# A change to a kernel

A Trainium2 kernel in raw Bass. Each change is traced through the code before it is run; then its result is given, and at the end why.

## The inputs

From the reference program:

~~~python
kernel_name = 'mk_flamingo_gated_d2_seqx_r4_4ac92a'
~~~

The reference program's inputs, by name, type and shape:

~~~text
x: float32 [8, 256, 256]
ctx_1024: float32 [8, 120, 256]
mask_Bx1xS2_bk0: bool [8, 1, 120]
mask_SxS2_fk0: float32 [256, 120]
mask_BxS2_bf0: bool [8, 120]
g_xattn: float32 [2]
g_ffn: float32 [2]
L0_xattn_Wq: float32 [256, 256]
L0_xattn_bq: float32 [256]
L0_xattn_Wk: float32 [256, 256]
L0_xattn_bk: float32 [256]
L0_xattn_Wv: float32 [256, 256]
L0_xattn_bv: float32 [256]
L0_xattn_Wo: float32 [256, 256]
L0_xattn_bo: float32 [256]
L0_ffn_Wq: float32 [16, 64, 256]
L0_ffn_Wk: float32 [16, 64, 256]
L0_ffn_Wv: float32 [8, 64, 256]
L0_ffn_Ws: float32 [16, 8, 256]
L0_ffn_Wd: float32 [16, 8, 256]
L0_ffn_Wo: float32 [8, 256, 64]
L1_xattn_W_q: float32 [256, 256]
L1_xattn_b_q: float32 [256]
L1_xattn_W_k: float32 [256, 256]
L1_xattn_b_k: float32 [256]
L1_xattn_W_v: float32 [256, 256]
L1_xattn_b_v: float32 [256]
L1_xattn_W_o: float32 [256, 256]
L1_xattn_b_o: float32 [256]
L1_ffn_Wg: float32 [256, 12]
L1_ffn_Wup: float32 [12, 256, 1024]
L1_ffn_bup: float32 [12, 1024]
L1_ffn_Wdown: float32 [12, 1024, 256]
L1_ffn_bdown: float32 [12, 256]
~~~

## The kernel

This version passes the check below. Parts that the changes do not touch are left out, as marked.

~~~python
from contextlib import ExitStack
import numpy as np
import concourse.bass as bass
from concourse import mybir
from concourse.alu_op_type import AluOpType as ALU
ACT = mybir.ActivationFunctionType
AX_X = mybir.AxisListType.X
F32 = mybir.dt.float32
F16 = mybir.dt.float16
BF16 = mybir.dt.bfloat16
I32 = mybir.dt.int32
U8 = mybir.dt.uint8
P = 128
# ... lines 14 to 21 left out
B, SQ, D = 8, 256, 256
SK = 120
H = 16
DK = D // H
DH = 64
# ... lines 27 to 29 left out
TPB = SQ // P
C = D // P
class Chain:
    def __init__(self, eng, sem, per=0, turn=0):
        self.eng, self.sem, self.base, self.per, self.n = eng, sem, turn * per, per, 0
# ... lines 35 to 42 left out
def bcast(ap, n):
    return ap.unsqueeze(2).to_broadcast([ap.shape[0], ap.shape[1], n])
def bcast_mid(ap, n):
    return ap.unsqueeze(1).to_broadcast([ap.shape[0], n, ap.shape[1]])
def matmul3(pe, out, terms):
    last = None
    for n, (lhs, rhs) in enumerate(terms):
        pe.matmul(out, lhs[0], rhs[0], start=(n == 0), stop=False)
        pe.matmul(out, lhs[0], rhs[1], start=False, stop=False)
        last = pe.matmul(out, lhs[1], rhs[0], start=False, stop=(n == len(terms) - 1))
    return last
# ... lines 54 to 65 left out
    one = bass.ds(tile, 1)
# ... lines 67 to 78 left out
def setup_stage(nc, a, s):
    with ExitStack() as ctx:
        sb = lambda name, shape, dt=F32: ctx.enter_context(nc.sbuf_tensor(name, shape, dt))
# ... lines 82 to 88 left out
        rows = sb("bias_rows", [8, P])
# ... lines 90 to 92 left out
        ps = ctx.enter_context(nc.psum_tensor("setup_psum", [P, SETUP_BANKS + 1, 512], F32))
# ... lines 94 to 114 left out
        for half in range(2):
# ... lines 116 to 152 left out
        def _(pool):
# ... lines 154 to 164 left out
            for n, k in enumerate(("L0_xattn_bq", "L0_xattn_bk", "L1_xattn_b_q", "L1_xattn_b_k")):
                pool.dma_start(rows[2 * n:2 * n + 2, :], b2(k)).then_inc(small_loaded, 16)
            row = lambda k: a[k].rearrange("(o n) -> o n", o=1)
            for n, k in enumerate(("L0_xattn_bv", "L1_xattn_b_v")):
                pool.dma_start(s.bv[:, n, :], row(k).partition_broadcast(P)).then_inc(small_loaded, 16)
            for n, k in enumerate(("L0_xattn_bo", "L1_xattn_b_o")):
                pool.dma_start(s.bo[:, n, :], row(k).partition_broadcast(P)).then_inc(small_loaded, 16)
            pool.dma_start(gates[:, 0:2], row("g_xattn").partition_broadcast(P)).then_inc(small_loaded, 16)
            pool.dma_start(gates[:, 2:4], row("g_ffn").partition_broadcast(P)).then_inc(small_loaded, 16)
# ... lines 174 to 239 left out
def run_slots(eng, slot, drains):
# ... lines 241 to 262 left out
def xattn_stage(nc, a, s, layer):
    t = f"x{layer}_"
    w = (s.w0, s.w1)[layer]
    with ExitStack() as ctx:
        sb = lambda name, shape, dt=F32: ctx.enter_context(nc.sbuf_tensor(t + name, shape, dt))
        sem = lambda name: ctx.enter_context(nc.semaphore(t + name))
        two = lambda name, shape, dt=F32: [sb(f"{name}{i}", shape, dt) for i in range(2)]
# ... lines 270 to 281 left out
        keep = two("keep", [P, SK])
        live = two("live", [P, 1])
        mx = two("mx", [P, HG])
        pr = two("pr", [P, HG, SK])
        pt = two("pt", [SK, 2, HG, P], F16)
# ... lines 287 to 290 left out
        ps = ctx.enter_context(nc.psum_tensor(t + "ps", [P, 8, 512], F32))
        front, back = ps[:, 0, :], ps[:, 1, :]
        S = lambda u: ps[:, 2 + u % 2, 0:HG * SK].rearrange("p (h k) -> p h k", h=HG)
# ... lines 294 to 298 left out
        front_ready = sem("front_ready")
# ... lines 300 to 318 left out
        def earlier(b, u, lag, do):
            if u >= lag and b < B:
                do(b, u - lag)
            elif u < lag and b >= 1:
# ... lines 323 to 346 left out
        def _(act):
            def evacuate(b, j):
                par = b % 2
                act.wait_ge(front_ready, XA_FRONT * b + j + 1)
                if j == XN_T:
                    ins = act.activation(xt[par][:, 0].rearrange("p c q -> p (c q)"), front, ACT.Copy, scale=SPLIT)
                elif j == CTX_T:
                    ins = act.activation(ct[par][:, 0].rearrange("p c k -> p (c k)"), front[:, 0:C * SK], ACT.Copy, scale=SPLIT)
                elif j == Q_T:
                    for to in (qf[par], qt[par][:, 0]):
                        for m in range(C):
                            ins = act.activation(to[:, m, :], front[:, m * SQ:(m + 1) * SQ], ACT.Identity,
                                                 bias=s.bqk[:, 4 * layer + m:4 * layer + m + 1], scale=UNSPLIT)
                else:
                    for m in range(C):
                        ins = act.activation(kf[par][:, m, :], front[:, m * SK:(m + 1) * SK], ACT.Identity,
# ... lines 363 to 407 left out
        def _(pe):
            pair = lambda ap, c, lo, n: tuple(ap[:, hl, c, lo:lo + n] for hl in range(2))
            def project(b, j):
                par = b % 2
                pe.wait_ge(front_done, XA_FRONT * b + j + 1)
                if j == XN_T:
                    pe.wait_ge(xn_ready, b + 1)
                    for c in range(C):
                        for ti in range(TPB):
                            last = pe.transpose(front[:, c * SQ + ti * P:c * SQ + (ti + 1) * P],
                                                xn[par][:, ti, c * P:(c + 1) * P], s.ident[:])
                elif j == CTX_T:
                    pe.wait_ge(loaded[par], 32 * (b // 2 + 1))
                    for c in range(C):
                        last = pe.transpose(front[:, c * SK:(c + 1) * SK], c_in[par][:, c * P:(c + 1) * P],
                                            s.ident[0:SK, 0:SK])
                elif j == V_:
                    last = matmul3(pe, front[0:SK, 0:D], [(pair(ct[par], c, 0, SK), pair(w[2], c, 0, D)) for c in range(C)])
                else:
                    wj, src, n = (w[0], xt[par], SQ) if j == Q_T else (w[1], ct[par], SK)
                    for m in range(C):
                        last = matmul3(pe, front[:, m * n:(m + 1) * n],
                                       [(pair(wj, c, m * P, P), pair(src, c, 0, n)) for c in range(C)])
                last.then_inc(front_ready, 1)
            def score(b, u):
# ... lines 433 to 439 left out
                rows = slice(ROWS32 * r, ROWS32 * r + ROWS32)
# ... lines 441 to 446 left out
                for m in range(C):
                    for n, (ql, kl) in enumerate(((0, 0), (0, 1), (1, 0))):
                        last = pe.matmul(S(u)[:, 2 * m:2 * m + 2, :], qt[par][rows, ql, m, ti * P:ti * P + P],
                                         km[par][rows, kl, m, :, :], start=False, stop=(m == C - 1 and n == 2))
# ... lines 451 to 459 left out
            def times_v(b, u):
# ... lines 461 to 466 left out
                for h, head in enumerate(heads(u)):
                    last = matmul3(pe, O(ti)[:, head, :],
                                   [(tuple(pt[u % 2][:, hl, h, :] for hl in range(2)),
                                     tuple(va[b % 2][:, hl, head, :] for hl in range(2)))])
# ... lines 471 to 478 left out
            def back_product(b, ti):
                pe.wait_ge(back_done, BACK * b + 2 * ti + 1)
                for hl in range(2):
                    pe.matmul(back[:, 0:D], s.e16[:], s.bo16[:, layer, hl, :], start=(hl == 0), stop=False)
                for c in range(C):
                    for n, (cl, wl) in enumerate(((0, 0), (0, 1), (1, 0))):
# ... lines 485 to 492 left out
            for b in range(B + 1):
                for u in range(XA_UNITS):
# ... lines 495 to 509 left out
                    elif b < B - 1 and u + 2 >= XA_UNITS:
                        score(b + 1, u + 2 - XA_UNITS)
        @block.vector
        def _(dve):
# ... lines 514 to 523 left out
            def masks(b):
# ... lines 525 to 527 left out
                if layer == 1:
                    chain(dve.tensor_scalar(keep[par][:], m_in[par][:], -1.0, 1.0, ALU.mult, ALU.add))
                dve.wait_ge(mask_ready, b + 1)
            def find_live(b):
                par = b % 2
                if layer == 0:
                    chain(dve.tensor_reduce(live[par][:], mb[par][:], AX_X, ALU.min))
                    chain(dve.tensor_scalar(live[par][:], live[par][:], -1.0, 1.0, ALU.mult, ALU.add))
            def evacuate(b, j):
# ... lines 537 to 539 left out
                if j == XN_T:
                    dve.scalar_tensor_tensor(xt[par][:, 1].rearrange("p c q -> p (c q)"), front, SPLIT,
                                             xt[par][:, 0].rearrange("p c q -> p (c q)"),
                                             ALU.mult, ALU.subtract).then_inc(front_done, 1)
                elif j == CTX_T:
                    dve.scalar_tensor_tensor(ct[par][:, 1].rearrange("p c k -> p (c k)"), front[:, 0:C * SK], SPLIT,
# ... lines 546 to 548 left out
                elif j == Q_T:
                    dve.tensor_tensor(qt[par][:, 1], qf[par][:], qt[par][:, 0], ALU.subtract).then_inc(front_done, 1)
                elif j == K_T:
# ... lines 552 to 555 left out
                else:
                    dve.wait_ge(front_ready, XA_FRONT * b + V_ + 1)
                    if b >= 2:
                        dve.wait_ge(pv_done, XA_UNITS * (b - 1))
                    chain(dve.scalar_tensor_tensor(vf[par][:], front[0:SK, 0:D], 1.0 / SPLIT, s.bv[0:SK, layer, :],
                                                   ALU.mult, ALU.add))
# ... lines 562 to 574 left out
            def normalise(b, ti):
# ... lines 576 to 581 left out
                dve.tensor_tensor(cn[:, ti, :].rearrange("p (h d) -> p h d", h=H), O(ti)[:, :, 0:DK],
                                  bcast(rs[:, ti, :], DK), ALU.mult).then_inc(o_done, 1)
# ... lines 584 to 587 left out
            def update(b, ti):
                j, tile = BACK * b + 2 * ti + 1, TPB * b + ti
                dve.wait_ge(back_ready, j + 1)
                dve.scalar_tensor_tensor(s.x[:, tile, :], back[:, 0:D], s.tgu[:, layer:layer + 1], s.x[:, tile, :],
                                         ALU.mult, ALU.add).then_inc(back_done, 1)
# ... lines 593 to 625 left out
F_XN, F_GATES, F_PV, F_Q, F_K, F_MIXV = "xn", "gates", "pv", "q", "k", "v"
FF_ORDER = ((F_XN, 0), (F_GATES, 0), (F_PV, 0), (F_PV, 1), (F_Q, 0), (F_K, 0), (F_Q, 1), (F_K, 1), (F_Q, 2), (F_K, 2),
            (F_Q, 3), (F_MIXV, 0), (F_MIXV, 1), (F_MIXV, 2), (F_MIXV, 3), (F_K, 3))
FF_FRONT = len(FF_ORDER)
FF_AT = {what: j for j, what in enumerate(FF_ORDER)}
# ... lines 631 to 633 left out
LOW_KINDS = (F_PV, F_Q, F_K, F_MIXV)
def bank_uses():
# ... lines 636 to 645 left out
    return {use: n for n, use in enumerate(uses)}
USE = bank_uses()
ORDER = list(USE)
HIGHS = [use for use in USE if use[1][0] != F_OUT]
HIGH = {use: n for n, use in enumerate(HIGHS)}
LOW = {use: n for n, use in enumerate(use for use in USE if use[1][0] in LOW_KINDS)}
LOWS = len([what for what in FF_ORDER if what[0] in LOW_KINDS])
GROUPS = 16
TG = SQ // GROUPS
# ... lines 655 to 661 stand in the diff
def ffn_stage(nc, a, s):
    t = "f_"
    pv_d = nc.dram_tensor("expert_values", (SQ, E0, 2 * DH), F16).ap()
    mix_d = nc.dram_tensor("value_mix", (SQ, E0, 2 * H), F16).ap()
    v_d = nc.dram_tensor("head_values", (SQ, H, 2 * VW), F16).ap()
    at_d = nc.dram_tensor("head_outputs", (SQ, H, 2 * DH), F16).ap()
    mask_d = [nc.dram_tensor(f"output_mask{i}", (SQ, H, 2 * E0), F16).ap() for i in range(2)]
    with ExitStack() as ctx:
        sb = lambda name, shape, dt=F32: ctx.enter_context(nc.sbuf_tensor(t + name, shape, dt))
        sem = lambda name: ctx.enter_context(nc.semaphore(t + name))
        two = lambda name, shape, dt=F32: [sb(f"{name}{i}", shape, dt) for i in range(2)]
        xn = sb("xn", [P, TPB, D])
        xt = two("xt", [P, 2, C, SQ], F16)
        qt = two("qt", [P, 2, H // 2, SQ], F16)
        kt = two("kt", [P, 2, H // 2, SQ], F16)
        g = sb("g", [P, TPB * GATES, E0])
        hit = sb("hit", [P, TPB * GATES, E0], F16)
        sel = sb("sel", [P, TPB, 2, H, E0], F16)
        top, top_rank = sb("top", [P, TPB * GATES]), sb("top_rank", [P, TPB * GATES], F16)
# ... lines 681 to 692 stand in the diff
        pr = two("pr", [P, TPB, SQ])
        pt = two("pt", [P, 2, TPB, TPB, P], F16)
        rs = two("rs", [P, 2 * TPB])
        at = sb("at", [P, TPB, H8, 2, DH])
        at_row = sb("at_row", [P, TPB, H, 2 * DH], F16)
        at_in_t = sb("at_in_t", [P, GROUPS, 2, 2 * DH], F16)
        mask_row = sb("mask_row", [P, TPB, H8, 2, E0, 2], F16)
        mask_in_t = sb("mask_in_t", [P, GROUPS * 2 * E0, 2], F16)
        spread_z = sb("spread_z", [P, GROUPS, 2, E0, TG], F16)
        zt = sb("zt", [P, 2, E0 // 2, P], F16)
        ps = ctx.enter_context(nc.psum_tensor(t + "ps", [P, 8, 512], F32))
        bank = lambda use: ps[:, USE[use] % 2, :]
        S = lambda h: ps[:, 2 + h % 2, :].rearrange("p (t k) -> p t k", t=TPB)
        PT = lambda h: ps[:, 4 + h % 2, :]
        O = lambda h: ps[:, 6 + (h // 2) % 2, 0:4 * VW].rearrange("p (h t d) -> p h t d", h=2, t=TPB)
        xn_ready = sem("xn_ready")
        front_ready = sem("front_ready")
# ... lines 710 to 717 left out
        v_out, v_in = [sem(f"v_out{i}") for i in range(TPB)], [sem(f"v_in{i}") for i in range(TPB)]
        at_out, at_in = [sem(f"at_out{i}") for i in range(TPB)], [sem(f"at_in{i}") for i in range(TPB)]
        v_spread, z_spread = sem("v_spread"), sem("z_spread")
# ... lines 721 to 732 left out
        def earlier(b, h, lag, do):
            if h >= lag and b < B:
                do(b, h - lag)
            elif h < lag and b >= 1:
                do(b - 1, h - lag + H)
        def parts_of(use):
            b, (what, r) = use
            if what == F_PV:
                return pv_row[:, r, :, 0:DH], pv_row[:, r, :, DH:2 * DH], 1.0 / SPLIT
            if what == F_Q:
# ... lines 743 to 749 stand in the diff
            def mask_back(b, par):
                sp.wait_ge(mask_out, 16 * (b + 1))
                if b >= 1:
                    sp.wait_ge(z_spread, TPB * b)
                sp.dma_start(mask_in_t[:].rearrange("p (g c) d -> p g (c d)", g=GROUPS),
                             mask_d[par].rearrange("(g t) (h x) c -> (t h) g (x c)", t=TG, x=2)).then_inc(mask_in, 16)
# ... lines 756 to 760 left out
            def values_back(b):
                sp.wait_ge(pv_out, 16 * (b + 1))
                if b >= 1:
                    sp.wait_ge(front_ready, USE[b - 1, (F_MIXV, 3)] + 1)
                sp.dma_start(pv_in_t[:], pv_d.rearrange("(g t) e c -> (t e) g c", t=TG)).then_inc(pv_in, 16)
# ... lines 766 to 769 left out
                sp.dma_start(mix_d.rearrange("(i p) e c -> p i (e c)", p=P),
                             mix_row[:].rearrange("p i e l h -> p i (e l h)")).then_inc(mix_out, 16)
                if b >= 2:
                    sp.wait_ge(mask_in, 16 * (b - 1))
                sp.dma_start(mask_d[par].rearrange("(i p) h c -> p i (h c)", p=P),
                             mask_row[:].rearrange("p i h x e d -> p i (h x e d)")).then_inc(mask_out, 16)
# ... lines 776 to 782 stand in the diff
                tiles = slice(ti * GT, ti * GT + GT)
# ... lines 784 to 791 stand in the diff
                sp.dma_start(vh[par][:, ti].rearrange("p h c -> p (h c)"),
                             v_d[ti * P:ti * P + P].rearrange("p h c -> p (h c)")).then_inc(v_in[ti], 16)
            def heads_out(b, ti):
                sp.wait_ge(at_rows, TPB * b + ti + 1)
                if b >= 1:
                    sp.wait_ge(at_in[ti], 16 * b)
                sp.dma_start(at_d[ti * P:ti * P + P].rearrange("p h c -> p (h c)"),
                             at_row[:, ti].rearrange("p h c -> p (h c)")).then_inc(at_out[ti], 16)
            def heads_back(b, ti):
                tiles = slice(ti * GT, ti * GT + GT)
                sp.wait_ge(at_out[ti], 16 * (b + 1))
                if b >= 1:
                    sp.wait_ge(front_ready, USE[b - 1, (F_Z, ti)] + 1)
                sp.dma_start(at_in_t[:, tiles].rearrange("p g x c -> p g (x c)"),
                             at_d[ti * P:ti * P + P].rearrange("(g t) (h x) c -> (t h) g (x c)", t=TG, x=2)).then_inc(at_in[ti], 16)
# ... lines 807 to 812 left out
            def slot(b, half, par):
# ... lines 814 to 830 left out
            for b in range(B + 1):
                slot(b, b // 2, b % 2)
        @block.gpsimd
        def _(pool):
            chain = Chain(pool, made)
            chain(pool.memset(same_t[:], 1.0))
            chain(pool.affine_select(out=same_t[:], in_=same_t[:], compare_op=ALU.is_ge, fill=0.0, base=0,
# ... lines 838 to 844 stand in the diff
                pool.wait_ge(gates_ready, b + 1)
                if b >= 1:
                    pool.wait_ge(mix_out, 16 * b)
                    pool.wait_ge(mask_out, 16 * b)
                by_e = mix[:].rearrange("p i h e -> p i e h")
                pool.tensor_copy(mix_row[:, :, :, 0, :], by_e).then_inc(mix_hi, 1)
                for ti in range(TPB):
                    for x in range(2):
                        pool.tensor_copy(mask_row[:, ti, :, x],
                                         sel[:, ti, 1, x * H8:x * H8 + H8, :].unsqueeze(3).to_broadcast([P, H8, E0, 2]))
                pool.wait_ge(mix_hi, b + 1)
                pool.tensor_tensor(mix_row[:, :, :, 1, :], by_e, mix_row[:, :, :, 0, :], ALU.subtract).then_inc(rows_made, 1)
            for b in range(B):
                rows(b)
        @block.scalar
        def _(act):
# ... lines 861 to 867 left out
            def high(b, j):
                use = b, FF_ORDER[j]
                what, r = use[1]
                act.wait_ge(front_ready, USE[use] + 1)
                front = bank(use)
                if what == F_XN:
                    ins = act.activation(xt[b % 2][:, 0].rearrange("p c q -> p (c q)"), front, ACT.Copy, scale=SPLIT)
                elif what == F_GATES:
                    act.activation(g[:].rearrange("p a e -> p (a e)"), front, ACT.Copy, scale=UNSPLIT)
                    act.activation(mix[:], front.rearrange("p (t v h e) -> p t v h e", t=TPB, v=2, h=H)[:, :, 0],
                                   ACT.Exp, scale=-UNSPLIT).then_inc(act_high, 1)
                    return
                else:
                    if what == F_PV and r == 0 and b >= 1:
                        act.wait_ge(pv_out, 16 * b)
                    if what == F_MIXV and r % 2 == 0 and b >= 1:
                        act.wait_ge(v_out[r // 2], 16 * b)
                    to, _, scale = parts_of(use)
                    ins = act.activation(to, front.rearrange("p (a c) -> p a c", a=to.shape[1]), ACT.Copy, scale=scale)
# ... lines 887 to 895 left out
            def normalise(b, hp):
                h = 2 * hp
                act.wait_ge(rs_done, H // 2 * b + hp + 1)
                for i in range(2):
                    h8, x = at_head(h + i)
                    for ti in range(TPB):
                        ins = act.activation(at[:, ti, h8, x, :], O(h)[:, i, ti, 0:DH], ACT.Copy,
                                             scale=rs[hp % 2][:, 2 * i + ti:2 * i + ti + 1])
                ins.then_inc(o_done, 1)
            def heads_hi(b, ti):
# ... lines 906 to 908 left out
                act.activation(at_row[:, ti, :, 0:DH], at[:, ti].rearrange("p h x d -> p (h x) d"), ACT.Copy).then_inc(at_hi, 1)
            def back_hi(b, ti):
                use = b, (F_Z, ti)
                act.wait_ge(front_ready, USE[use] + 1)
# ... lines 913 to 916 left out
            for b in range(B + 1):
                for h in range(H):
# ... lines 919 to 929 left out
                    if h % 2 == 1:
                        if h >= 5 and b < B:
                            normalise(b, (h - 5) // 2)
                        elif h < 5 and b >= 1:
                            normalise(b - 1, (h - 5) // 2 + H // 2)
        @block.tensor
        def _(pe):
            pair = lambda ap, c, lo, n: tuple(ap[:, hl, c, lo:lo + n] for hl in range(2))
            def score(b, h):
# ... lines 939 to 943 left out
                rows = slice(DH * (h % 2), DH * (h % 2) + DH)
                for ti in range(TPB):
                    last = matmul3(pe, S(h)[:, ti, :],
                                   [(tuple(qt[par][rows, hl, h // 2, ti * P:ti * P + P] for hl in range(2)),
                                     tuple(kt[par][rows, hl, h // 2, :] for hl in range(2)))])
# ... lines 949 to 958 left out
                last.then_inc(pt_ready, 1)
            def times_v(b, h):
                if h == 0:
                    for ti in range(TPB):
                        pe.wait_ge(v_in[ti], 16 * (b + 1))
                pair_no = H // 2 * b + h // 2
# ... lines 965 to 975 stand in the diff
                if what == F_XN:
                    pe.wait_ge(x_done, b + 1)
                elif what == F_GATES:
                    pe.wait_ge(act_high, HIGH[use] + 1)
                elif what == F_Z:
                    pe.wait_ge(z_done, TPB * b + r + 1)
                elif what == F_OUT:
                    pe.wait_ge(out_done, TPB * b + r + 1)
                else:
                    pe.wait_ge(low_done, LOW[use] + 1)
            def open_bank(use):
                if USE[use] >= 2:
                    bank_left(ORDER[USE[use] - 2])
                return bank(use)
            def project(b, j):
# ... lines 991 to 997 stand in the diff
                if what == F_XN:
                    pe.wait_ge(xn_ready, b + 1)
                    for c in range(C):
                        for ti in range(TPB):
                            last = pe.transpose(front[:, c * SQ + ti * P:c * SQ + (ti + 1) * P],
                                                xn[:, ti, c * P:(c + 1) * P], s.ident[:])
                elif what == F_GATES:
                    pe.wait_ge(x_done, b + 1)
                    for ti in range(TPB):
                        last = matmul3(pe, front[:, ti * 256:(ti + 1) * 256],
                                       [(pair(xt[par], c, ti * P, P), pair(s.fg, c, 0, 2 * H * E0)) for c in range(C)])
                elif what == F_PV:
                    for c in range(C):
                        for n, (xl, wl) in enumerate(((0, 0), (0, 1), (1, 0))):
# ... lines 1012 to 1022 stand in the diff
                        last = matmul3(pe, front[:, m * SQ:(m + 1) * SQ],
                                       [(pair(w, c, (2 * r + m) * P, P), pair(xt[par], c, 0, SQ)) for c in range(C)])
                last.then_inc(front_ready, 1)
            def mixed_back(b, ti):
                use = b, (F_Z, ti)
# ... lines 1028 to 1030 left out
                for gl in range(GT):
                    gi = ti * GT + gl
                    for x in range(2):
                        for hl in range(2):
                            for odd in range(2):
                                last = pe.matmul(z[odd * DH:odd * DH + DH, :, gl * TG:gl * TG + TG],
                                                 at_in_t[:, gi, x, hl * DH:hl * DH + DH], spread_z[:, gi, x, odd::2, :],
                                                 start=(x + hl == 0), stop=(x + hl == 2))
                last.then_inc(front_ready, 1)
            def back_product(b, ti):
                out = open_bank((b, (F_OUT, ti)))
                pe.wait_ge(z_done, TPB * b + ti + 1)
                matmul3(pe, out[:, 0:D],
                        [(tuple(zt[:, hl, ec, :] for hl in range(2)), tuple(s.fo[:, hl, ec, :] for hl in range(2)))
                         for ec in range(E0 // 2)]).then_inc(front_ready, 1)
# ... lines 1046 to 1049 left out
            for b in range(B + 1):
                for h in range(H):
# ... lines 1052 to 1057 left out
                    elif b < B - 1 and h + 2 >= H:
# ... lines 1059 to 1065 left out
        def _(dve):
            chain = Chain(dve, step)
            def gate_choice(part):
                chosen = sel[:].rearrange("p t v h e -> p (t v h) e")
                ranks = bcast_mid(rank16[:], TPB * GATES)
                if part == 0:
                    chain(dve.tensor_scalar(mix[:], mix[:], 1.0, None, ALU.add))
                    chain(dve.reciprocal(mix[:], mix[:]))
                    chain(dve.tensor_reduce(top[:], g[:], AX_X, ALU.max))
                elif part == 1:
                    chain(dve.tensor_tensor(hit[:], g[:], bcast(top[:], E0), ALU.is_equal))
                    chain(dve.tensor_tensor(hit[:], hit[:], ranks, ALU.mult))
                    chain(dve.tensor_reduce(top_rank[:], hit[:], AX_X, ALU.max))
                elif part == 2:
                    chain(dve.tensor_tensor(chosen, hit[:], bcast(top_rank[:], E0), ALU.is_equal))
                    chain(dve.scalar_tensor_tensor(g[:], chosen, MASKED, g[:], ALU.mult, ALU.add))
                elif part == 3:
                    chain(dve.tensor_reduce(top[:], g[:], AX_X, ALU.max))
                    chain(dve.tensor_tensor(hit[:], g[:], bcast(top[:], E0), ALU.is_equal))
                    chain(dve.tensor_tensor(hit[:], hit[:], ranks, ALU.mult))
                else:
                    chain(dve.tensor_reduce(top_rank[:], hit[:], AX_X, ALU.max))
                    chain(dve.tensor_tensor(hit[:], hit[:], bcast(top_rank[:], E0), ALU.is_equal))
                    chain(dve.tensor_tensor(chosen, chosen, hit[:], ALU.add))
# ... lines 1090 to 1102 left out
                a_ = to.shape[1]
                dve.scalar_tensor_tensor(to, bank(use).rearrange("p (a c) -> p a c", a=a_), scale, hi, ALU.mult,
                                         ALU.subtract).then_inc(low_done, 1)
            def normalised_x(b):
                for ti in range(TPB):
                    tile = TPB * b + ti
# ... lines 1109 to 1126 stand in the diff
                if b >= 1:
                    dve.wait_ge(front_ready, USE[b - 1, (F_Z, ti)] + 1)
                n = GT * 2 * E0
                dve.tensor_tensor(spread_z[:, ti * GT:ti * GT + GT].rearrange("p g x e (t d) -> p (g x e) t d", d=2),
                                  mask_in_t[:, ti * n:ti * n + n, :].unsqueeze(2).to_broadcast([P, n, TG // 2, 2]),
                                  same_t[:].rearrange("p (t d) -> p t d", d=2).unsqueeze(1).to_broadcast([P, n, TG // 2, 2]),
                                  ALU.mult).then_inc(z_spread, 1)
            def heads_lo(b, ti):
                dve.wait_ge(at_hi, TPB * b + ti + 1)
                dve.tensor_tensor(at_row[:, ti, :, DH:2 * DH], at[:, ti].rearrange("p h x d -> p (h x) d"),
                                  at_row[:, ti, :, 0:DH], ALU.subtract).then_inc(at_rows, 1)
# ... lines 1138 to 1148 left out
            def reciprocals(b, hp):
# ... lines 1150 to 1152 left out
                dve.reciprocal(r, O(h)[:, :, :, DH]).then_inc(rs_done, 1)
# ... lines 1154 to 1158 left out
            def update(b, ti):
                use, tile = (b, (F_OUT, ti)), TPB * b + ti
                dve.wait_ge(front_ready, USE[use] + 1)
                dve.scalar_tensor_tensor(s.x[:, tile, :], bank(use)[:, 0:D], s.tgu[:, 2:3], s.x[:, tile, :],
                                         ALU.mult, ALU.add).then_inc(out_done, 1)
# ... lines 1164 to 1168 left out
            for j in range(FF_FRONT - 1):
# ... lines 1170 to 1176 left out
                if j + 1 in VALUE_STEPS:
                    spread_values(0, VALUE_STEPS.index(j + 1))
            for b in range(B + 1):
                for h in range(H):
# ... lines 1181 to 1185 left out
                    if h % 2 == 1:
                        if h >= 5 and b < B:
                            reciprocals(b, (h - 5) // 2)
                        elif h < 5 and b >= 1:
# ... lines 1190 to 1206 left out
                    if b < B - 1:
                        if h == GATE_STEPS[0]:
                            dve.wait_ge(act_high, HIGH[b + 1, (F_GATES, 0)] + 1)
                        if h in GATE_STEPS:
                            gate_choice(GATE_STEPS.index(h))
                        if h in VALUE_STEPS:
# ... lines 1213 to 1219 stand in the diff
BT = TPB * P
NB = (TOP1 * TILES * P + E1 * (BT - 1)) // BT
CHOICES = TOP1 * TILES
UP_PAIRS = M // 2
LAST_TURN = (NB - 4) // 2
TOKENS = TILES * P
META = 1 + E1
WIDE = 272
RING = 6
# ... lines 1229 to 1241 left out
def run_blocks(eng, slot):
    for j in range(3):
        slot(j, j % 2, j // 2)
    with eng.Fori(1, LAST_TURN) as i:
        slot(2 * i + 1, 1, i)
        slot(2 * i + 2, 0, i + 1)
    for j in range(2 * LAST_TURN + 1, NB):
        slot(j, j % 2, j // 2)
def moe_stage(nc, a, s, out):
    t = "m_"
    rows_in = s.rows_in
    with ExitStack() as ctx:
        sb = lambda name, shape, dt=F32: ctx.enter_context(nc.sbuf_tensor(t + name, shape, dt))
# ... lines 1255 to 1259 left out
        with ExitStack() as work:
            buf = lambda name, shape, dt=F32: work.enter_context(nc.sbuf_tensor(t + name, shape, dt))
            two = lambda name, shape, dt=F32: [buf(f"{name}{i}", shape, dt) for i in range(2)]
            uraw, draw = two("uraw", [P, C, HID]), two("draw", [P, M, D])
            us, dsp = two("us", [P, 2, C, HID], F16), two("ds", [P, 2, M, D], F16)
            xg = [buf(f"xg{i}", [P, TPB, WIDE]) for i in range(RING)]
            xt = two("xt", [P, 2, C, BT], F16)
            ps = work.enter_context(nc.psum_tensor(t + "ps", [P, 8, 512], F32))
            bue = two("bue", [P, M])
# ... lines 1269 to 1273 left out
    for ti in range(TPB):
# ... lines 1275 to 1277 left out
class ExpertWeights:
# ... lines 1279 to 1286 left out
    def load_up(self, sp, j, par, turn=0, first=False):
# ... lines 1288 to 1292 left out
    def load_down(self, sp, j, par, turn=0, first=False):
# ... lines 1294 to 1308 left out
    def split_up_lo(self, dve, j, par, turn=0):
        e = dve.value_load(self.expert_of[0:1, bass.ds(j, 1)], min_val=0, max_val=E1 - 1)
        dve.tensor_copy(self.bue[par][:].unsqueeze(1), self.s.bup[:, bass.ds(e, 1), :])
# ... lines 1312 to 1318 left out
def route(nc, s, t, sem, ps, xt, xg, rows_in, row_of, expert_of, weights, ident16, out):
# ... lines 1320 to 1332 left out
    with ExitStack() as prep:
        sb = lambda name, shape, dt=F32: prep.enter_context(nc.sbuf_tensor(t + name, shape, dt))
        two = lambda name, shape, dt=F32: [sb(f"{name}{i}", shape, dt) for i in range(2)]
# ... lines 1336 to 1345 left out
        before, ones = sb("before", [P, P], F16), sb("ones", [P, P], F16)
        place = sb("place", [P, TILES, E1])
        top = sb("top", [P, 3, TILES])
        filled, blocks, sums = sb("filled", [P, E1], I32), sb("blocks", [P, E1]), two("sums", [P, SHIFT + E1])
# ... lines 1350 to 1370 left out
        def _(pool):
# ... lines 1372 to 1377 left out
            pool.tensor_copy(row_2[:], bcast(row_i[:], 2))
# ... lines 1379 to 1423 left out
        def _(pe):
            def gate(k):
                pe.wait_ge(tr_done, k + 1)
                for ti in range(TPB):
                    last = matmul3(pe, G[:, TPB * k + ti, :],
                                   [(tuple(xt[k % 2][:, hl, c, ti * P:(ti + 1) * P] for hl in range(2)),
                                     tuple(s.wg[:, hl, c, :] for hl in range(2))) for c in range(C)])
# ... lines 1431 to 1440 left out
            for k in range(B):
# ... lines 1442 to 1444 left out
                for hl in range(2):
                    for c in range(C):
                        for ti in range(TPB):
                            at = (hl * C + c) * SQ + ti * P
                            last = pe.transpose(tr(k)[:, at:at + P], limbs[:, TPB * k + ti, hl, c * P:(c + 1) * P], ident16[:])
# ... lines 1450 to 1478 left out
        def lo_part(dve, k):
            tiles = slice(TPB * k, TPB * k + TPB)
            dve.wait_ge(xn_hi, k + 1)
            dve.scalar_tensor_tensor(limbs[:, tiles, 1, :], xf[k % 2], SPLIT, limbs[:, tiles, 0, :],
                                     ALU.mult, ALU.subtract).then_inc(xn_split, 1)
        @block.vector
        def _(dve):
# ... lines 1486 to 1502 left out
            for r in range(TOP1):
                most = top[:, min(r, 1), :]
                chain(dve.tensor_reduce(most, src, AX_X, ALU.max))
                chain(dve.tensor_tensor(hit[:], src, bcast(most, E1), ALU.is_equal))
                chain(dve.tensor_tensor(hit[:], hit[:], bcast_mid(s.rank[:], TILES), ALU.mult))
                chain(dve.tensor_reduce(top[:, 2, :], hit[:], AX_X, ALU.max))
                chain(dve.tensor_tensor(chosen[:, r], hit[:], bcast(top[:, 2, :], E1), ALU.is_equal))
                if r < TOP1 - 1:
                    chain(dve.scalar_tensor_tensor(work[:], chosen[:, r], MASKED, src, ALU.mult, ALU.add))
                    src = work[:]
            chain(dve.tensor_tensor(sel[:], chosen[:, 0], chosen[:, 1], ALU.add))
            chain(dve.tensor_tensor(sel[:], sel[:], chosen[:, 2], ALU.add))
            dve.tensor_copy(sel16[:], sel[:]).then_inc(sel_ready, 1)
            dve.tensor_tensor(work[:], g[:], bcast(top[:, 0, :], E1), ALU.subtract).then_inc(shifted, 1)
# ... lines 1517 to 1521 left out
            chain(dve.tensor_reduce(top[:, 1, :], cw[:], AX_X, ALU.add))
            chain(dve.reciprocal(top[:, 2, :], top[:, 1, :]))
            chain(dve.tensor_scalar(top[:, 2, :], top[:, 2, :], s.tg[:, 3:4], None, ALU.mult))
            dve.tensor_tensor(cw_out, cw[:], bcast(top[:, 2, :], E1), ALU.mult).then_inc(cw_ready, 1)
            dve.wait_ge(counted, 1)
            chain(dve.tensor_scalar(filled[:], TOTAL, float(BT - 1), None, ALU.add))
# ... lines 1528 to 1530 left out
            for i, back in enumerate((1, 2, 4, 8)):
                chain(dve.tensor_tensor(sums[i % 2][:, SHIFT:], sums[1 - i % 2][:, SHIFT:],
                                        sums[1 - i % 2][:, SHIFT - back:SHIFT + E1 - back], ALU.add))
            chain(dve.tensor_tensor(start[:], ends, blocks[:], ALU.subtract))
            chain(dve.scalar_tensor_tensor(place[:], bcast_mid(start[:], TILES), float(BT), RANK, ALU.mult, ALU.add))
            chain(dve.tensor_tensor(picked[:].rearrange("p r t e -> p r (t e)"), chosen[:].rearrange("p r t e -> p r (t e)"),
                                    bcast_mid(place[:].rearrange("p t e -> p (t e)"), TOP1), ALU.mult))
            chain(dve.tensor_reduce(slot_f[:], picked[:].rearrange("p r t e -> p (r t) e"), AX_X, ALU.add))
# ... lines 1539 to 1541 left out
            dve.tensor_copy(lane_2[:], bcast(lane_i[:], 2))
            chain(dve.tensor_copy(column_2[:], bcast(column_i[:], 2)))
            chain(dve.tensor_tensor(past[:], bcast(nth_f[:], E1), bcast_mid(ends[0:1, :], NB), ALU.is_ge))
            chain(dve.tensor_reduce(expert_f[:], past[:], AX_X, ALU.add))
            dve.tensor_scalar(expert_of[:], expert_f[:], float(E1 - 1), None, ALU.min).then_inc(experts_ready, 1)
            spread = lambda ap, k: ap.unsqueeze(2).to_broadcast([P, TILES, k, 2])
            counting = lambda k: lanes[:, 0:2 * k].rearrange("p (k d) -> p k d", d=2).unsqueeze(1).to_broadcast([P, TILES, k, 2])
            for r in range(TOP1):
                group = slice(r * TILES, (r + 1) * TILES)
# ... lines 1551 to 1559 left out
            for q in range(B):
                pair = slice(TPB * q, TPB * q + TPB)
                dve.wait_ge(b_ready, q + 1)
                dve.tensor_tensor(s.x[:, pair, :], s.x[:, pair, :], BASE(q), ALU.add).then_inc(b_done, 1)
def run_experts(nc, s, t, sem, ctx, ps, xg, xt, rows_in, row_of, ident16, out, weights):
    sb = lambda name, shape, dt=F32: ctx.enter_context(nc.sbuf_tensor(t + name, shape, dt))
    two = lambda name, shape, dt=F32: [sb(f"{name}{i}", shape, dt) for i in range(2)]
    hf = sb("hf", [P, UP_PAIRS, 2, BT])
    hs = two("hs", [P, 2, M, BT], F16)
    yo = two("yo", [P, TPB, D])
# ... lines 1570 to 1598 left out
    def _(pool):
        rows_of = out.rearrange("b s d -> (b s) d")
        pool.wait_ge(out_based, 16)
        for j in range(NB):
# ... lines 1603 to 1607 left out
            for ti in range(TPB):
                pool.indirect_dma_start(rows_of, bass.IndirectOffsetOnAxis(xg[j % RING][:, ti, D:D + 1].bitcast(I32), 0),
                                        yo[j % 2][:, ti, :], None, bounds_check=TOKENS - 1, oob_is_err=False,
                                        compute_op=ALU.add).then_inc(y_added[j % 2], 16)
# ... lines 1612 to 1614 left out
    def _(act):
# ... lines 1616 to 1632 left out
        def slot(j, par, turn):
# ... lines 1634 to 1639 left out
    def _(pe):
# ... lines 1641 to 1643 left out
        def turn_rows(j, par, turn):
# ... lines 1645 to 1647 left out
            rows = xg[j % RING][:].bitcast(F16)
# ... lines 1649 to 1664 left out
        def down(j, par, turn):
            pe.wait_ge(h_done, UP_PAIRS * (j + 2))
            pe.wait_ge(down_split, 2 + j + 1)
            for ti in range(TPB):
                pe.wait_ge(y_done, TPB * j + ti + 1)
                matmul3(pe, Y(ti),
                        [(tuple(hs[par][:, hl, m, ti * P:(ti + 1) * P] for hl in range(2)),
                          tuple(weights.dsp[par][:, hl, m, :] for hl in range(2))) for m in range(M)]).then_inc(y_ready, 1)
# ... lines 1673 to 1675 left out
        def slot(j, par, turn):
# ... lines 1677 to 1720 left out
        sb = lambda name, shape, dt=F32: ctx.enter_context(nc.sbuf_tensor(name, shape, dt))
# ... lines 1722 to 1732 left out
        s.row, s.row_f, s.first, s.limb = sb("row", [P, 1], I32), sb("row_f", [P, 1]), sb("first", [P, 1]), sb("limb", [P, 3])
# ... lines 1734 to 1790 left out
~~~

## The check

Each version is built for the chip and then run in the instruction-level simulator with its race detector on. The run must end, and the outputs must be finite and agree with the reference within bounds. A version can fail by a data race, a semaphore race, a deadlock, NaN or inf, wrong values, a read of memory that it has not written, or a refusal by the build. The simulator fills memory that was never written with NaN and refuses most reads of bytes that still belong to an earlier tile. The race detector takes semaphore waits and drains, with what follows from them, as order. Queue order serves between TensorE's matmuls and transposes, except in the row-tile case below; on another engine it does not order a compute instruction's write after an earlier compute instruction's read, whatever the distance. It also counts as data races, when nothing orders them, two engines on one PSUM bank and 32-partition quadrant, reads included; two matmuls from different row tiles of one tiling mode into one bank and quadrant; and two Pool instructions in which different Q7 cores both read or both write the same 16 partitions, the cores being counted from each operand's start partition. A wait on an engine's compute instruction covers its earlier compute instructions. Most reads of SBUF or PSUM bytes last written under another tensor's name are refused, padding included.

## Change 1, to the kernel above

~~~diff
--- before.py
+++ after.py
@@ -655,7 +655,7 @@
 H8 = H // 2
 GATES = 2 * H
 VW = DH + 1
-SPREAD = 4
+HALF = TG // 2
 GT = GROUPS // TPB
 def at_head(h):
     return h % H8, h // H8
@@ -681,12 +681,12 @@
         rank16 = sb("rank16", [P, E0], F16)
         mix = sb("mix", [P, TPB, H, E0])
         same_t = sb("same_t", [P, TG], F16)
-        same = sb("same", [P, TG, H8], F16)
+        same = sb("same", [P, HALF, H], F16)
         pv_row = sb("pv_row", [P, TPB, E0, 2 * DH], F16)
         pv_in_t = sb("pv_in_t", [P, GROUPS, 2 * DH], F16)
         mix_row = sb("mix_row", [P, TPB, E0, 2, H], F16)
-        mix_in_t = sb("mix_in_t", [P, GROUPS, 4, H8], F16)
-        spread_v = two("spread_v", [P, SPREAD, 4, TG, H8], F16)
+        mix_in_t = sb("mix_in_t", [P, GROUPS, 2, H], F16)
+        spread_v = two("spread_v", [P, GT, 2, HALF, H], F16)
         v_row = sb("v_row", [P, GROUPS, 2, 2 * VW], F16)
         vh = two("vh", [P, TPB, H, 2 * VW], F16)
         nb = two("nb", [P, TPB])
@@ -743,7 +743,7 @@
                 return qt[b % 2][:, 0, 2 * r:2 * r + 2, :], qt[b % 2][:, 1, 2 * r:2 * r + 2, :], UNSPLIT
             if what == F_K:
                 return kt[b % 2][:, 0, 2 * r:2 * r + 2, :], kt[b % 2][:, 1, 2 * r:2 * r + 2, :], UNSPLIT / DH ** 0.5
-            rows = v_row[:, SPREAD * r:SPREAD * r + SPREAD].rearrange("p g x c -> p (g x) c")
+            rows = v_row[:, GT * (r // 2):GT * (r // 2) + GT, r % 2, :]
             return rows[:, :, 0:DH], rows[:, :, VW:VW + DH], 1.0 / SPLIT
         @block.sync
         def _(sp):
@@ -776,7 +776,7 @@
             def mixes_back(b):
                 sp.wait_ge(mix_out, 16 * (b + 1))
                 if b >= 1:
-                    sp.wait_ge(v_spread, SPREAD * b)
+                    sp.wait_ge(v_spread, TPB * b)
                 sp.dma_start(mix_in_t[:].rearrange("p g l h -> p g (l h)"),
                              mix_d.rearrange("(g t) e c -> (t e) g c", t=TG)).then_inc(mix_in, 16)
             def head_values(b, par, ti):
@@ -784,8 +784,8 @@
                 sp.wait_ge(low_done, LOW[b, (F_MIXV, 2 * ti + 1)] + 1)
                 if b >= 1:
                     sp.wait_ge(v_in[ti], 16 * b)
-                sp.dma_start(v_d[ti * P:ti * P + P].rearrange("(g t) (h x) c -> (t h) g (x c)", t=TG, x=2),
-                             v_row[:, tiles].rearrange("p g x c -> p g (x c)")).then_inc(v_out[ti], 16)
+                sp.dma_start(v_d[ti * P:ti * P + P].rearrange("(g t) h c -> (t h) g c", t=HALF),
+                             v_row[:, tiles].rearrange("p g j c -> p (g j) c")).then_inc(v_out[ti], 16)
                 sp.wait_ge(v_out[ti], 16 * (b + 1))
                 if b >= 2:
                     sp.wait_ge(pv_done, H * (b - 1))
@@ -838,7 +838,7 @@
                                      pattern=[[-H8, TG]], channel_multiplier=1))
             chain(pool.affine_select(out=same_t[:], in_=same_t[:], compare_op=ALU.is_ge, fill=0.0, base=H8 - 1,
                                      pattern=[[H8, TG]], channel_multiplier=-1))
-            chain(pool.tensor_copy(same[:], bcast(same_t[:], H8)))
+            chain(pool.tensor_tensor(same[:], bcast(same_t[:, 0:HALF], H), bcast(same_t[:, HALF:TG], H), ALU.add))
             chain(pool.memset(v_row[:, :, :, DH:DH + 1], 1.0))
             chain(pool.memset(v_row[:, :, :, VW + DH:VW + DH + 1], 0.0))
             def rows(b):
@@ -965,11 +965,10 @@
                 if h % 2 == 0 and pair_no >= 2:
                     pe.wait_ge(o_done, pair_no - 1)
                 pe.wait_ge(pt_done, H * b + h + 1)
-                row = 2 * at_head(h)[0] + at_head(h)[1]
                 for ti in range(TPB):
                     last = matmul3(pe, O(h)[:, h % 2, ti, :],
                                    [(tuple(pt[h % 2][:, hl, c, ti, :] for hl in range(2)),
-                                     tuple(vh[b % 2][:, c, row, hl * VW:hl * VW + VW] for hl in range(2))) for c in range(TPB)])
+                                     tuple(vh[b % 2][:, c, h, hl * VW:hl * VW + VW] for hl in range(2))) for c in range(TPB)])
                 last.then_inc(pv_done, 1)
             def bank_left(use):
                 b, (what, r) = use
@@ -991,7 +990,7 @@
                 use, par = (b, FF_ORDER[j]), b % 2
                 what, r = use[1]
                 if what == F_MIXV:
-                    pe.wait_ge(v_spread, SPREAD * b + r + 1)
+                    pe.wait_ge(v_spread, TPB * b + r // 2 + 1)
                     if r == 0:
                         pe.wait_ge(pv_in, 16 * (b + 1))
                 front = open_bank(use)
@@ -1012,11 +1011,11 @@
                             last = pe.matmul(front, xt[par][:, xl, c, r * P:r * P + P], s.fv[:, wl, c, :],
                                              start=(c + n == 0), stop=(c == C - 1 and n == 2))
                 elif what == F_MIXV:
-                    for n in range(2 * SPREAD):
-                        gl, x = n // 2, n % 2
-                        last = matmul3(pe, front[:, n * DH:(n + 1) * DH],
-                                       [(tuple(spread_v[r % 2][:, gl, 2 * hl + x].rearrange("p t h -> p (t h)") for hl in range(2)),
-                                         tuple(pv_in_t[:, SPREAD * r + gl, hl * DH:hl * DH + DH] for hl in range(2)))])
+                    half = slice(DH * (r % 2), DH * (r % 2) + DH)
+                    for gl in range(GT):
+                        last = matmul3(pe, front[:, gl * DH:(gl + 1) * DH],
+                                       [(tuple(spread_v[r // 2][half, gl, hl].rearrange("p t h -> p (t h)") for hl in range(2)),
+                                         tuple(pv_in_t[half, GT * (r // 2) + gl, hl * DH:hl * DH + DH] for hl in range(2)))])
                 else:
                     w = s.fq if what == F_Q else s.fk
                     for m in range(2):
@@ -1109,18 +1108,16 @@
                     ins = dve.tensor_scalar(xn[:, ti, :], s.x[:, tile, :], s.mv[:, tile, 0:1], s.rstd[:, tile:tile + 1],
                                             ALU.subtract, ALU.mult)
                 ins.then_inc(xn_ready, 1)
-            def spread_values(b, r):
-                if r == 0:
+            def spread_values(b, ti):
+                if ti == 0:
                     dve.wait_ge(mix_in, 16 * (b + 1))
-                if r >= 2:
-                    dve.wait_ge(front_ready, USE[b, (F_MIXV, r - 2)] + 1)
-                elif b >= 1:
-                    dve.wait_ge(front_ready, USE[b - 1, (F_MIXV, r + 2)] + 1)
-                n = SPREAD * 4
-                dve.tensor_tensor(spread_v[r % 2][:].rearrange("p g l t h -> p (g l) t h"),
-                                  mix_in_t[:, SPREAD * r:SPREAD * r + SPREAD].rearrange("p g l h -> p (g l) h")
-                                  .unsqueeze(2).to_broadcast([P, n, TG, H8]),
-                                  same[:].unsqueeze(1).to_broadcast([P, n, TG, H8]), ALU.mult).then_inc(v_spread, 1)
+                if b >= 1:
+                    dve.wait_ge(front_ready, USE[b - 1, (F_MIXV, 2 * ti + 1)] + 1)
+                n = GT * 2
+                dve.tensor_tensor(spread_v[ti][:].rearrange("p g l t h -> p (g l) t h"),
+                                  mix_in_t[:, GT * ti:GT * ti + GT].rearrange("p g l h -> p (g l) h")
+                                  .unsqueeze(2).to_broadcast([P, n, HALF, H]),
+                                  same[:].unsqueeze(1).to_broadcast([P, n, HALF, H]), ALU.mult).then_inc(v_spread, 1)
             def spread_masks(b, ti):
                 if ti == 0:
                     dve.wait_ge(mask_in, 16 * (b + 1))
@@ -1213,7 +1210,7 @@
                             spread_values(b + 1, VALUE_STEPS.index(h))
             rsqrt_all(dve, Chain(dve, s.stage_step, RSQRT_LINKS, 1), s)
 GATE_STEPS = [2, 3, 4, 5, 6]
-VALUE_STEPS = [10, 11, 12, 13]
+VALUE_STEPS = [10, 12]
 HEADS_STEPS = [4, 4]
 MASK_STEPS = [7, 8]
 M = HID // P
~~~

### Trace

1. Hunks in order.
- Constants: `SPREAD = 4` goes, `HALF = TG // 2` comes.
- Buffers: `same` is [P, HALF, H], `mix_in_t` is [P, GROUPS, 2, H], `spread_v` is a pair of [P, GT, 2, HALF, H].
- `parts_of`: MIXV takes a tile's groups from `r // 2` and index `r % 2` of `v_row`.
- `mixes_back`: waits `v_spread` at `TPB * b`.
- `head_values`: new DRAM and SBUF patterns for `v_d` and `v_row`.
- Pool: `same` becomes the sum of two halves of `same_t`.
- `times_v`: the row in `vh` is `h`.
- `project`: new `v_spread` count; MIXV matmuls read 64 partitions.
- `spread_values`: two calls per batch, new `front_ready` wait.
- `VALUE_STEPS = [10, 12]`.

2. Sizes. `front` holds 512 floats as `TPB * GATES * E0` with GATES 32 and TPB 2, so E0 = 8. H = 16, H8 = 8, TG = 16, GT = 8, HALF = 8, VW = 65. Old `spread_v` was 4·4·16·8·2 = 4096 bytes each, new is 8·2·8·16·2 = 4096. `same` is 128 elements both ways, `mix_in_t` 512 both ways. Space does not move.

3. Is `same` right? `same_t[p, t]` is 1 where 0 ≤ p − 8t ≤ 7, so t = p // 8. The new line adds `bcast(same_t[:, 0:HALF], H)` and `bcast(same_t[:, HALF:TG], H)`, each [P, 8, 16]. Partition 5 gives t = 0; partition 69 (p // 8 = 8) gives t = 0; partition 127 gives t = 7. At most one summand is 1, so values stay 0 or 1. Both inputs and the output are SBUF fp16 on the same 128 partitions, so each Q7 core reads only its own partitions. It is still one `chain` call, so the count on `made` is unchanged. The DVE's wait for it is in left-out lines.

4. `mix_in_t` load. `mix_row` is (e, l, h) per token, `mix_d` is (SQ, 8, 32), and the destination "p g (l h)" is [128, 16, 32]. Partition t·8 + e, group g then holds hi heads 0..15, then lo heads. The old split 2·hl + x with 8 heads is the same bytes under another shape, so natural head order is right.

5. Spread instruction. Output `spread_v[ti]` as "p (g l) t h" is [128, 16, 8, 16]. First input is groups 8·ti..8·ti+7 as [128, 16, 16], broadcast at dim 2 to the same shape; second is `same` broadcast at dim 1. n = GT·2 = 16 agrees. Three free dims, as in the kept `spread_masks` instruction. Result: mix[token 16g + p // 8, e, h] where t = (p // 8) % 8, else 0.

6. MIXV matmul, r = 0: partitions 0..63 hold tokens t = 0..7 of each group. `lhs` is [64, 128] with column t·16 + h, `rhs` is [64, 64]; the product is the sum over e of mix·pv for token 16g + t. r = 1: partitions 64..127, tokens 8..15, and `same` maps them to t = 0..7. r = 3: groups 8..15, upper half, `spread_v[1]`. Output columns run gl·64 to 512, one bank. Stationary and moving operands start on the same partition, 0 or 64, which the Trainium skill (TensorE tiling part) asks for.

7. Accumulation. `matmul3` begins each group with start and finishes all three terms before the next gl. A later start clears bits over the bank; the Trainium skill (PSUM page) says bits only, not data, and no earlier group is resumed. Values stand.

8. Do row tiles 0 and 64 now collide in one bank? All matmuls of one r use one row tile. Could r = 0 and r = 1 share `ps[:, USE % 2]`? Even if other uses fall between them, two uses of one bank are separated by `open_bank`, whose `bank_left(ORDER[USE[use] - 2])` waits `low_done` at `LOW[use] + 1` for a MIXV, the product's own DVE reader, which comes after the matmuls completed. Chained two by two, every same-bank pair is ordered by semaphore. Scores, also K = 64, write banks 2 and 3. F_Z's matmuls, with K = 128, use the same two-bank rotation; their opening line is left out. No conflict shows.

9. Evacuation. `v_row[:, 8·(r // 2):+8, r % 2, :]` is [128, 8, 130]; `rows[:, :, 0:64]` and `[65:129]` give a = 8, matching `front` as (8, 64). Columns 64 and 129 come from the memsets on the unchanged shape. So all 130 columns are written before the DMA.

10. When may `v_row` be overwritten? r = 0 and r = 1 fill groups 0..7, r = 2 and 3 fill 8..15. ACT waits `v_out[r // 2]` at 16·b for even r, before the first write to that tile; odd r follows on ACT. `head_values` waits `low_done` for MIXV 2·ti + 1, the second half of that same tile. Old and new tile ranges coincide, so the waits still guard the right bytes.

11. DMA out. `v_d[ti·128:+128]` as "(g t) h c -> (t h) g c" with t = 8 is [128, 16, 130]; t's step is 16·130 and h's is 130, one uniform step. Source "p (g j) c" is [128, 16, 130], index 2·gl + j. Token 8·(2gl + j) + t = 16gl + 8j + t, which agrees with step 6. All 128·16 rows of the tile are written once. 128 partitions and 2048 runs of 260 bytes are far below the descriptor limit. SBUF steps only dim 0 across partitions.

12. `times_v`. `vh` is loaded as token, (h c); `v_d`'s head index is now natural, so `vh[..., h, ...]` is right. The old row 2·h8 + x belonged to the old interleave and leaves with it.

13. Counts on `v_spread`: two per batch. Batch 0: r = 0, 1 wait 1; r = 2, 3 wait 2. Batch 3: 7, 7, 8, 8. Batch 7: 15, 15, 16, 16; total 16. `mixes_back(b)` waits 2·b, both spreads of b − 1, before overwriting `mix_in_t`.

14. Reuse of `spread_v[ti]`: readers in b − 1 are MIXV 2·ti and 2·ti + 1; the wait is `USE[b - 1, (F_MIXV, 2 * ti + 1)] + 1`, the later one. In b = 0 there is no earlier reader. The removed in-batch waits protected two buffers cycled over four spreads; now each buffer has one writer per batch, so nothing is left uncovered.

15. Can the new steps deadlock? Prologue: j + 1 = 10 issues ti = 0, j + 1 = 12 issues ti = 1. FF_ORDER has MIXV 0..3 at 11, 12, 13, 14. Even if the DVE's low part of index 11 or earlier stands before the second spread, MIXV 0 needs only count 1. MIXV 2 needs count 2, given where the old third spread stood. Steady loop: h = 10 and 12 for b + 1, waiting on MIXV 1 and MIXV 3 of b, issued a batch earlier. Old steps 10 and 11 waited MIXV 2 and 3, so nothing later is demanded. Batch 7's spreads come at b = 6; the guard `b < B - 1` stops there. Index 0..1 matches ti.

16. Left-out lines might name `SPREAD` or rebind `HALF`; none printed does, and nothing rests on that.

17. Weighing: layout, counts, buffer reuse and bank order all close. The riskiest new access is the half-array MIXV matmul at row tile 64 into a front bank shared in turn with row tile 0; `pe.wait_ge(low_done, LOW[use] + 1)` through `open_bank` closes it. The forecast is a pass.

Verdict before the run: it passes the check (chance of passing: 91 in 100).

### Result

The version passed the check. It also gave the right result on a Trainium2 chip.

## Why change 1 passed

A near version failed with a data race:

~~~text
PsumBankConflict: PSUM bank conflict (core 0): PE WRITE(f_ps) and the earlier PE WRITE(f_ps) both use PSUM bank 1, partitions 0-31, and nothing orders them: the earlier instruction is PE instruction #2103 and engine PE is only synchronized with PE instructions through #2090. PSUM collision: two Tensor Engine matmuls from different row tiles (stationary operands at SBUF partitions 0 and 64, tiling mode 64x128) write the same PSUM bank quadrant (partitions 0-127 and 0-127) without ordering. The PE array runs different row tiles of one tiling mode concurrently; on trn2 this is NRT error 1004 (PSUM_COLLISION) at 4 or more fp32 columns per matmul and silently wrong sums at 1-2 columns.
[cut]
~~~

From that version to this one (the hunks that bear on the fault; 7 others are left out):

~~~diff
--- before.py
+++ after.py
@@ -1013,12 +1012,9 @@
                                              start=(c + n == 0), stop=(c == C - 1 and n == 2))
                 elif what == F_MIXV:
-                    for gl in range(SPREAD):
-                        for n, (sl, vl) in enumerate(((0, 0), (0, 1), (1, 0))):
-                            for half in range(2):
-                                rows, slot = slice(DH * half, DH * half + DH), 2 * gl + half
-                                last = pe.matmul(front[:, slot * DH:(slot + 1) * DH],
-                                                 spread_v[r % 2][rows, gl, sl].rearrange("p t h -> p (t h)"),
-                                                 pv_in_t[rows, SPREAD * r + gl, vl * DH:vl * DH + DH],
-                                                 start=(n == 0), stop=(n == 2))
+                    half = slice(DH * (r % 2), DH * (r % 2) + DH)
+                    for gl in range(GT):
+                        last = matmul3(pe, front[:, gl * DH:(gl + 1) * DH],
+                                       [(tuple(spread_v[r // 2][half, gl, hl].rearrange("p t h -> p (t h)") for hl in range(2)),
+                                         tuple(pv_in_t[half, GT * (r // 2) + gl, hl * DH:hl * DH + DH] for hl in range(2)))])
                 else:
                     w = s.fq if what == F_Q else s.fk
~~~

The easiest break was the half-array MIXV product. Its operands start at partition 0 or 64, so its matmuls use two row tiles, and the check counts two row tiles of one tiling mode in one bank and quadrant as a race, queue order notwithstanding. The PSUM page and the message state the same rule.

`half = slice(DH * (r % 2), DH * (r % 2) + DH)` stands outside the `gl` loop, so all 24 matmuls of one use come from one row tile. Between uses of a bank, `open_bank` calls `bank_left(ORDER[USE[use] - 2])`. After a MIXV that waits `low_done` at `LOW[use] + 1`, raised by the DVE instruction that reads the bank.

The near version put `for half in range(2)` innermost. Neighbouring matmuls alternated partitions 0 and 64 and wrote different columns of the same `front`, with no wait between. Its message names that: PE writes to `f_ps` bank 1, stationary operands at partitions 0 and 64, mode 64x128. The source lines of the pair are not named; the MIXV loop is the likely place, since scores, also 64 rows, keep row tile `h % 2` in bank `2 + h % 2`.

The trace in hindsight. Step 8 decided it: one row tile per use, and `low_done` between uses of a bank. Recounted: 2048 fp16 elements, 4096 bytes, per `spread_v` buffer old and new; MIXV at indices 11 to 14; `v_spread` waits 7, 7, 8, 8 in batch 3 and 15, 15, 16, 16 in batch 7; 2048 runs of 260 bytes in the DMA.

Step 3 left the DVE's wait on `made` to unseen lines, step 8 the opening of F_Z, step 15 part of the prologue and step 16 the unprinted uses of `SPREAD`. The pass settles these for the simulator, and the correct chip run separately shows a right result there.

To carry over. When a matmul is cut to half the partitions, list which row tile each instruction uses and which bank it writes: different row tiles of one tiling mode in one bank and quadrant need a wait or an explicit drain between them, even at disjoint columns.
